# A change to a kernel

A Trainium2 kernel in raw Bass. Each change is traced through the code before it is run; then its result is given, and at the end why.

## The inputs

The reference program's inputs, by name, type and shape:

~~~text
x: float32 [64, 128, 256]
ctx_1024: float32 [64, 128, 256]
g_xattn: float32 [2]
g_ffn: float32 [2]
L0_xattn_W_qkv: float32 [256, 768]
L0_xattn_W_proj: float32 [256, 256]
L0_xattn_b_proj: float32 [256]
L0_ffn_router_w: float32 [8, 256]
L0_ffn_w1: float32 [8, 256, 1024]
L0_ffn_b1: float32 [8, 1024]
L0_ffn_w2: float32 [8, 1024, 256]
L0_ffn_b2: float32 [8, 256]
L1_xattn_wq: float32 [256, 256]
L1_xattn_wk: float32 [256, 256]
L1_xattn_wv: float32 [256, 256]
L1_xattn_wo: float32 [256, 256]
L1_ffn_gate_W: float32 [256, 4]
L1_ffn_gate_b: float32 [4]
L1_ffn_W1: float32 [4, 256, 256]
L1_ffn_b1: float32 [4, 256]
L1_ffn_g1: float32 [4, 256]
L1_ffn_be1: float32 [4, 256]
L1_ffn_W2: float32 [4, 256, 256]
L1_ffn_b2: float32 [4, 256]
L1_ffn_g2: float32 [4, 256]
L1_ffn_be2: float32 [4, 256]
~~~

## The kernel

This version passes the check below. Parts that the changes do not touch are left out, as marked.

~~~python
from contextlib import ExitStack
import concourse.bass as bass
from concourse import mybir
P = 128
ALU = mybir.AluOpType
ACT = mybir.ActivationFunctionType
AX_X = mybir.AxisListType.X
F32 = mybir.dt.float32
F32R = mybir.dt.float32r
BF16 = mybir.dt.bfloat16
I32 = mybir.dt.int32
U32 = mybir.dt.uint32
LN_EPS = 1e-5
class At:
    def __init__(self, pair, off, span=2):
        if isinstance(pair, int):
            pair, off = 0, span * pair + off
        self.pair, self.off, self.span = pair, off, span
    def __add__(self, n):
        return At(self.pair, self.off + n, self.span)
    def __sub__(self, n):
        return At(self.pair, self.off - n, self.span)
    @property
    def known(self):
        return isinstance(self.pair, int)
    @property
    def begun(self):
        return not self.known or self.off >= 0
    @property
    def at_edge(self):
        return self.known and self.off >= 0
    @property
    def parity(self):
        return self.off % 2
    def times(self, n, plus=0):
        return self.pair * (self.span * n) + (self.off * n + plus)
    def ring(self, count, n, plus=0):
        assert self.known or self.span % count == 0
        return self.pair * (self.span // count * n) + ((self.off // count) * n + plus)
    def within(self, count):
        return not self.known or 0 <= self.off < count
class Signal:
    def __init__(self, sem, per=1, base=0):
        self.sem, self.per, self.base = sem, per, base
    def after(self, batches):
        return Signal(self.sem, self.per, self.base + batches * self.per)
    def of(self, b):
        return self.sem
    def at(self, b, nth=None):
        return b.times(self.per, self.base + (self.per if nth is None else nth))
# ... lines 51 to 55 left out
    def of(self, b):
        return self.sems[b.off % len(self.sems)]
    def at(self, b):
        return b.ring(len(self.sems), 16 * self.per, self.base + 16 * self.per)
def run_steps(eng, count, lead, tail, warm, step, span=2, start=None):
# ... lines 61 to 65 left out
    last = (count - lead) // span * span
    for s in range(-lead if start is None else start, first):
        step(At(0, s, span))
    with eng.Fori(first // span, last // span) as turn:
        for n in range(span):
            step(At(turn, n, span))
    for s in range(last, count + tail):
        step(At(0, s, span))
def flamingo_gated(nc, x, ctx_in, consts, gates, wq, wk, wv, wp, b_proj, router, w1_0, b1_0, w2_0, b2_0,
                   gate_w, gate_w_first, w1_1, w1_first_1, b2_1, g1_1, be1_1, w2_1, g2_1, be2_1, out):
    B, S, D = x.shape
    C = D // P
    H = 16
    DH = D // H
# ... lines 80 to 89 left out
    E1 = w1_1.shape[2]
    SOFT = float(DH) ** -0.5
# ... lines 92 to 101 stand in the diff
    F_AFTER = 67
    FIRST_WEIGHTS, FIRST_SPLIT, SPLIT_PARTS = 1, 5, 8
    assert E0 * CAP // P % ZERO_PARTS == 0
    es = ExitStack()
    with es:
        def sb(name, shape, dt=F32):
            return es.enter_context(nc.sbuf_tensor(name, shape, dt))
# ... lines 109 to 114 left out
        x1_d = nc.dram_tensor("x1_d", (B, S, D), F32, kind="Internal").ap()
# ... lines 116 to 119 left out
        ps = es.enter_context(nc.psum_tensor("ps", [P, 8, 512], F32))
        scores = ps[:, 0:4, :]
        b4, b5, b6, b7 = (ps[:, n, :] for n in (4, 5, 6, 7))
        cst = sb("cst", [P, consts.shape[1]])
# ... lines 124 to 134 left out
        at = 288
# ... lines 136 to 138 left out
        ones_r = sb("ones_r", [P, P], F32R)
        tri = sb("tri", [P, P], BF16)
        ones_bf = sb("ones_bf", [P, P], BF16)
        g_in = sb("g_in", [P, 4])
        g_t = sb("g_t", [P, 4])
# ... lines 144 to 150 stand in the diff
        onehot = sb("onehot", [P, CH + 1, E0], BF16)
        slot_all = sb("slot_all", [P, B], I32)
        wgt_all = sb("wgt_all", [P, B])
        w_q = sb("w_q", [P, C, D])
        w_k = sb("w_k", [P, C, D])
        wk_lo = sb("wk_lo", [P, C, D], F32R)
        wk_hi = sb("wk_hi", [P, C, D], F32R)
        w_vp = sb("w_vp", [P, C, D])
        wv_hi = sb("wv_hi", [P, C, D], F32R)
        wv_lo = sb("wv_lo", [P, C, D], F32R)
        wp_hi = sb("wp_hi", [P, C, D], F32R)
        wp_lo = sb("wp_lo", [P, C, D], F32R)
        bp_g = sb("bp_g", [P, D])
        w_r = sb("w_r", [P, C, E0])
# ... lines 165 to 171 stand in the diff
        y_in = psb("y_in", [P, 4, D])
        slot_in = psb("slot_in", [P, 4, 1], I32)
        rows8 = psb("rows8", [P, 8, D])
        x2 = xh2 = rows8
        st1 = psb("st1", [P, 6])
        mv1 = psb("mv1", [P, 2])
        rs1 = psb("rs1", [P, 2])
        xh = psb("xh", [P, D])
        x_t = psb("x_t", [P, C, P])
        x2_t = psb("x2_t", [P, C, P])
        q_in = psb("q_in", [P, 4, 2, P])
        k_in = psb("k_in", [P, 2, 2, 2, P])
        q_r = psb("q_r", [P, 2, 2, P], F32R)
        qm = psb("qm", [P, 2, 2, 2, P])
        km_r = psb("km_r", [P, 2, 2, 2, P], F32R)
        prob_t = psb("prob_t", [P, H, P])
        o_pad = psb("o_pad", [P, 4, P])
        rden = psb("rden", [P, H])
        o_n = psb("o_n", [P, H, DH])
# ... lines 191 to 193 left out
        x1 = psb("x1", [P, 4, D])
# ... lines 195 to 321 left out
        attention = signals(
            "", {},
            dict(slot_read=1, x2_done=1, n1_stats=2, n1_rstd=2, xh_done=1, x_turned=1, x_t_done=1, q_done=1, q_out=2, k_done=1, k_out=1, c_hi_done=1, c_lo_done=1,
                 km_done=1, qm_done=1, v_done=1, v_out=1, s1_done=1, max_done=1, max_turned=1, nmax_done=1, s2_done=1, exp_done=1,
                 av_done=1, o_pad_done=1, o1_done=1, o_norm=2, o2_done=1, o_t_done=2, o_lo_done=1, pr_done=1, res_biased=1, x1_done=1,
# ... lines 327 to 366 left out
        def row(t, b):
            if b.known:
                return t[b.off]
            return t[bass.ds(b.times(1), 1)].rearrange("a p n -> p (a n)")
        block = es.enter_context(nc.Block())
        @block.sync
        def _(sp):
# ... lines 374 to 397 left out
            def layer1_weights():
                sp.wait_ge(s_padded, 3)
                for dst, src in ((w1f, w1_1), (w2f, w2_1), (gw_in, gate_w), (gw_first, gate_w_first), (w1_first, w1_first_1), (b2_raw, b2_1), (g1_in, g1_1),
                                 (be1_in, be1_1), (g2_in, g2_1), (be2_in, be2_1)):
                    sp.dma_start(dst[0:E1] if dst is be2_in else dst[:], src).then_inc(s_fw, 16)
            def attention_weights(n):
                for dst, src in ((w_q, wq), (w_k, wk), (w_vp, wv)):
                    sp.dma_start(dst[:], src[n]).then_inc(s_w[n], 16)
            def fstep(s):
                b = s + 4
                if b.within(B):
                    if (b - 8).begun:
                        sp.wait_ge(f["summed"].of(b - 8), f["summed"].at(b - 8))
                    if s.known and s.off < B + TAIL[1] - F_AFTER:
                        sp.wait_ge(y1["x1_stored"].of(b), y1["x1_stored"].at(b))
                    sp.dma_start(x3[:, b.off % 8, :], row(x3_d, b)).then_inc(f["x3_came"].of(b), 16)
                b = s - 4
                if b.within(B):
                    sp.wait_ge(f["mix"].of(b), f["mix"].at(b))
                    sp.dma_start(row(out, b), x4[:, b.parity, :]).then_inc(f["x4_stored"].of(b), 16)
            for n in range(2):
# ... lines 419 to 421 left out
                if n == 0:
                    sp.dma_start(bp_g[:], b_proj).then_inc(s_bp, 16)
                x_src = x if n == 0 else x1_d
                dst_d = x1_d if n == 0 else x3_d
                def step(s):
                    if n == 0 and s.known and s.off == FIRST_WEIGHTS:
# ... lines 428 to 439 stand in the diff
                            sp.wait_ge(y["c_lo_done"].of(e - 3), y["c_lo_done"].at(e - 3))
                        for t in range(2):
                            b = e + t
                            sp.dma_start(c_t[:, e.off // 2 % 2, :, t, :], row(ctx_in, b).rearrange("p (c k) -> p c k", c=C))\
                                .then_inc(y["c_came"].of(b), 16)
                    b = s - 5
                    if b.within(B):
                        sp.wait_ge(y["x1_done"].of(b), y["x1_done"].at(b))
                        sp.dma_start(row(dst_d, b), x1[:, b.off % 4, :]).then_inc(y["x1_stored"].of(b), 16)
# ... lines 449 to 457 left out
                    if n == 1 and s.known and s.off >= F_AFTER - 4:
                        fstep(At(0, s.off - F_AFTER))
# ... lines 460 to 462 left out
                run_steps(sp, B, LEAD, TAIL[n], WARM, step, None)
                for b in range(B - 4, B):
                    sp.wait_ge(y["x1_stored"].of(At(0, b)), y["x1_stored"].at(At(0, b)))
# ... lines 466 to 497 left out
        def _(pool):
# ... lines 499 to 505 left out
            def fstep(s):
# ... lines 507 to 539 left out
                if b.within(B):
# ... lines 541 to 543 left out
                    nc.gpsimd.tensor_tensor(u2s[:], u2g[:, b.parity, 0:2, :], u2g[:, b.parity, 2:4, :], ALU.add).then_inc(f["halved"].sem, 1)
                b = s - 2
                if b.within(B):
                    pool.wait_ge(f["halved"].of(b), f["halved"].at(b))
                    nc.gpsimd.tensor_tensor(u2t[:], u2s[:, 0, :], u2s[:, 1, :], ALU.add).then_inc(f["summed"].sem, 1)
                    pool.wait_ge(f["summed"].of(b), f["summed"].at(b, 1))
                    nc.gpsimd.tensor_tensor(rest[:, b.parity, :], u2t[:], x3[:, b.off % 8, :], ALU.add).then_inc(f["summed"].sem, 1)
                b = s - 3
                if b.within(B):
# ... lines 553 to 556 left out
                    nc.gpsimd.tensor_tensor(x4[:, b.parity, :], rest[:, b.parity, :], mixed[:, b.parity, :], ALU.add).then_inc(f["mix"].sem, 1)
            for n in range(2):
                y = sy[n]
                def masked(dst, src):
                    return nc.gpsimd.tensor_tensor(dst, src.unsqueeze(2).to_broadcast([P, 2, 2, P]),
                                                   head_mask.unsqueeze(1).unsqueeze(3).to_broadcast([P, 2, 2, P]), ALU.mult)
                def rstd(stats, mv, rs, steps, b):
                    pool.wait_ge(stats.of(b), stats.at(b))
                    if (b - 1).begun:
                        pool.wait_ge(steps.of(b - 1), steps.at(b - 1))
                    nc.gpsimd.tensor_tensor(rs[:, 0:1], mv[:, 1:2], eps, ALU.add).then_inc(steps.sem, 1)
# ... lines 568 to 574 stand in the diff
                        rstd(y["n1_stats"], mv1, rs1, y["n1_rstd"], b)
                    b = s - 5
                    if n == 0 and b.within(B):
# ... lines 578 to 584 stand in the diff
                        nc.gpsimd.tensor_copy(slot_in[:, b.off % 4, :], token(slot_all, b)).then_inc(y["slot_read"].sem, 1)
                        pool.wait_ge(y["slot_read"].of(b), y["slot_read"].at(b))
                        if not b.known:
# ... lines 588 to 592 left out
                    b = s - 1
                    if n == 0 and b.within(B):
# ... lines 595 to 601 stand in the diff
                        pool.wait_ge(y["o_t_done"].of(b), y["o_t_done"].at(b))
                        if (b - 2).begun:
                            pool.wait_ge(y["pr_done"].of(b - 2), y["pr_done"].at(b - 2))
                        nc.gpsimd.tensor_tensor(o_lo[:, b.parity], o_t[:, b.parity], o_hi[:, b.parity], ALU.subtract)\
                            .then_inc(y["o_lo_done"].sem, 1)
                    b = s
                    if b.within(B):
                        if (b - 2).begun:
                            pool.wait_ge(y["s1_done"].of(b - 2), y["s1_done"].at(b - 2))
                        pool.wait_ge(y["k_out"].of(b), y["k_out"].at(b))
                        masked(km_r[:, b.parity], k_in[:, b.off // 2 % 2, :, b.off % 2, :]).then_inc(y["km_done"].sem, 1)
                        if (b - 2).begun:
                            pool.wait_ge(y["s2_done"].of(b - 2), y["s2_done"].at(b - 2))
                        pool.wait_ge(y["q_out"].of(b), y["q_out"].at(b, 1))
                        masked(qm[:, b.parity], q_in[:, b.off % 4]).then_inc(y["qm_done"].sem, 1)
                    e = s + 2
                    if e.off % 2 == 0 and e.within(B):
                        r = e.off // 2 % 3
                        pool.wait_ge(y["c_hi_done"].of(e + 1), y["c_hi_done"].at(e + 1))
                        nc.gpsimd.tensor_tensor(c_lo[:, r], c_t[:, e.off // 2 % 2], c_hi[:, r], ALU.subtract)\
                            .then_inc(y["c_lo_done"].sem, 2)
# ... lines 623 to 644 left out
        def _(act):
# ... lines 646 to 650 left out
            def fstep(s):
# ... lines 652 to 683 left out
                if b.within(B):
# ... lines 685 to 687 left out
                    nc.scalar.activation(gw8_t[0:E1, b.parity, :], ps[0:E1, 1, 0:P], ACT.Copy).then_inc(f["gw_t_done"].sem, 1)
# ... lines 689 to 699 left out
            for n in range(2):
                y = sy[n]
                act.wait_ge(s_w[n], 48)
# ... lines 703 to 723 stand in the diff
                            act.wait_ge(y["q_done"].of(b - 1), y["q_done"].at(b - 1))
                        nc.scalar.activation(x_t[:].rearrange("p a k -> p (a k)"), b7[:, P:P + D], ACT.Copy)\
                            .then_inc(y["x_t_done"].sem, 1)
                    b = s - 4
                    if b.within(B):
# ... lines 729 to 733 left out
                        nc.scalar.activation(o_t[:, b.parity].rearrange("p a k -> p (a k)"), b4[:, 0:D], ACT.Copy).then_inc(y["o_t_done"].sem, 1)
                        nc.scalar.activation(o_hi[:, b.parity].rearrange("p a k -> p (a k)"), b4[:, 0:D], ACT.Copy).then_inc(y["o_t_done"].sem, 1)
                    b = s - 3
                    if b.within(B):
                        act.wait_ge(y["av_done"].of(b), y["av_done"].at(b))
# ... lines 739 to 744 stand in the diff
                        act.wait_ge(y["c_came"].of(e), y["c_came"].at(e))
                        act.wait_ge(y["c_came"].of(e + 1), y["c_came"].at(e + 1))
                        if (e - 5).begun:
                            act.wait_ge(y["v_done"].of(e - 5), y["v_done"].at(e - 5))
                        nc.scalar.activation(c_hi[:, r].rearrange("p c t k -> p (c t k)"),
                                             c_t[:, e.off // 2 % 2].rearrange("p c t k -> p (c t k)"), ACT.Copy).then_inc(y["c_hi_done"].sem, 2)
                    b = s - 6
                    if n == 0 and b.within(B):
                        act.wait_ge(y["x2_turned"].of(b), y["x2_turned"].at(b))
# ... lines 754 to 769 stand in the diff
                        if (b - 1).begun:
                            act.wait_ge(y["av_done"].of(b - 1), y["av_done"].at(b - 1))
                        nc.scalar.activation(prob_t[:].rearrange("p a k -> p (a k)"), scores.rearrange("p a k -> p (a k)"),
# ... lines 773 to 781 left out
                    if n == 0 and s.known and FIRST_SPLIT <= s.off < FIRST_SPLIT + SPLIT_PARTS:
                        k = s.off - FIRST_SPLIT
                        cols = slice(k * 4096 // SPLIT_PARTS, (k + 1) * 4096 // SPLIT_PARTS)
                        act.wait_ge(z["w_came"].of(At(0, 0)), z["w_came"].at(At(0, 0)))
                        nc.scalar.activation(w_hl[:, 0, 0, cols], w_raw0[:, cols], ACT.Copy)\
                            .then_inc(s_first_hi if k < SPLIT_PARTS - 1 else z["wh_done"].sem, 1 if k < SPLIT_PARTS - 1 else PARTS)
                    if n == 1 and s.off == LAST_SPLIT:
                        act.wait_ge(s_fw, 16 * 10)
                        nc.scalar.activation(be2_in[0:E1], be2_in[0:E1], ACT.Copy, scale=g_t[0:E1, 3:4]).then_inc(s_fset, 1)
                    if n == 1 and s.off == LAST_SPLIT + 12:
                        act.wait_ge(s_fset2, 8)
                        nc.scalar.activation(w1_hi[:, 0], w1f[:, 0], ACT.Copy).then_inc(s_fset, 1)
                    if n == 1 and s.off == LAST_SPLIT + 13:
                        act.wait_ge(s_fset2, 9)
                        nc.scalar.activation(w1_hi[:, 1], w1f[:, 1], ACT.Copy).then_inc(s_fset, 1)
                        nc.scalar.activation(gw_hl[:, :, 0, :], gw_in[:], ACT.Copy).then_inc(s_fset, 1)
# ... lines 798 to 851 left out
        def _(pe):
# ... lines 853 to 855 left out
            def fstep(s):
# ... lines 857 to 865 left out
                if b.within(B):
# ... lines 867 to 869 left out
                    for half in range(2):
                        dst = ps[:, 2 + half, :]
                        two = slice(2 * half, 2 * half + 2)
# ... lines 873 to 907 left out
                    mm.then_inc(f["x_turned"].sem, 1)
# ... lines 909 to 938 left out
            for n in range(2):
# ... lines 940 to 955 left out
                    mm.then_inc(y["s2_done"].sem, 1)
                def max_scores(b):
# ... lines 958 to 970 left out
                    mm.then_inc(y["s1_done"].sem, 1)
                def step(s):
# ... lines 973 to 983 left out
                    if b.within(B):
                        p = b.parity
                        pe.wait_ge(y["v_out"].of(b), y["v_out"].at(b))
                        pe.wait_ge(y["exp_done"].of(b), y["exp_done"].at(b))
                        if (b - 2).begun:
                            pe.wait_ge(y["x1_done"].of(b - 2), y["x1_done"].at(b - 2))
                        elif (b - 1).begun:
                            pe.wait_ge(y["o_pad_done"].of(b - 1), y["o_pad_done"].at(b - 1))
# ... lines 992 to 998 stand in the diff
                    if n == 0 and b.within(B):
                        pe.wait_ge(y["xh2_done"].of(b), y["xh2_done"].at(b))
                        if (b + 2).within(B):
                            pe.wait_ge(y["o_t_done"].of(b + 2), y["o_t_done"].at(b + 2))
# ... lines 1003 to 1025 stand in the diff
                    b = s - 2
                    if b.within(B):
                        pe.wait_ge(y["nmax_done"].of(b), y["nmax_done"].at(b))
                        scores_turned(b)
                    b = s - 3
                    if b.within(B):
# ... lines 1032 to 1034 left out
                        elif (b - 1).begun:
# ... lines 1036 to 1039 left out
                    if n == 0:
                        counts = (s - 10).off % CH == 0 and (s - 10).within(B)
                        routes = (s - 6).within(B)
                        if (counts or routes) and not (s - 3).within(B):
                            if (s - 5).within(B):
                                pe.wait_ge(y["x1_done"].of(s - 5), y["x1_done"].at(s - 5))
                            else:
                                pe.wait_ge(y["lg_read"].of(s - 7), y["lg_read"].at(s - 7))
                        if counts:
                            c = chunk(s - 10)
                            pe.wait_ge(y["top_steps"].of(c), y["top_steps"].at(c))
                            pe.matmul(b6[:, 272:272 + 5 * E0], tri[:], onehot[:].rearrange("p t e -> p (t e)"),
                                      start=True, stop=False, skip_group_check=True)
                            for j in range(CH):
                                mm = pe.matmul(b6[:, 272 + (j + 1) * E0:272 + 5 * E0], ones_bf[:],
# ... lines 1055 to 1057 left out
                        if routes:
                            b = s - 6
                            pe.wait_ge(y["x2_t_done"].of(b), y["x2_t_done"].at(b))
                            for c in range(C):
# ... lines 1062 to 1068 stand in the diff
                            pe.wait_ge(y["nmax_done"].of(b - 2), y["nmax_done"].at(b - 2))
                        for c in range(C):
                            mm = pe.transpose(b7[:, (1 + c) * P:(2 + c) * P], xh[:, c * P:(c + 1) * P], ident)
                        mm.then_inc(y["x_turned"].sem, 1)
                    b = s - 4
                    if b.within(B):
                        pe.wait_ge(y["o_lo_done"].of(b), y["o_lo_done"].at(b))
                        if not (b + 1).within(B):
                            pe.wait_ge(y["x1_done"].of(b - 1), y["x1_done"].at(b - 1))
                        if b.known and b.off == 0:
                            pe.wait_ge(s_wp[n], 3)
                        for c in range(C):
                            for ot, w in ((o_hi, wp_hi), (o_hi, wp_lo), (o_lo, wp_hi)):
# ... lines 1082 to 1110 stand in the diff
                        pe.wait_ge(y["exp_done"].of(At(0, B - 1)), y["exp_done"].at(At(0, B - 1)))
                    if n == 1 and s.known and s.off >= F_AFTER - 4:
                        fstep(At(0, s.off - F_AFTER))
                run_steps(pe, B, LEAD, TAIL[n], WARM, step, None)
                if n == 0:
# ... lines 1116 to 1124 left out
                    turn(At(0, 0))
                    for n_g in range(NH):
                        g = At(0, n_g)
# ... lines 1128 to 1160 left out
        def _(dve):
# ... lines 1162 to 1184 left out
            def out_of_psum(b, half):
                if (b - 2).begun:
                    dve.wait_ge(f["halved"].of(b - 2), f["halved"].at(b - 2))
                two = slice(2 * half, 2 * half + 2)
                nc.vector.tensor_tensor(u2g[:, b.parity, two, :].rearrange("p e n -> p (e n)"), ps[:, 6 + half, :],
                                        g2_in[:, two, :].rearrange("p e n -> p (e n)"), ALU.mult).then_inc(f["u_done"].sem, 1)
            def fstep(s):
# ... lines 1192 to 1249 left out
                if b.within(B):
# ... lines 1251 to 1253 left out
                    nc.vector.bn_stats(fst[:], x3[:, b.off % 8, :]).then_inc(f["st"].sem, 1)
# ... lines 1255 to 1259 left out
                    nc.vector.tensor_scalar(fmv[:, 1:2], fmv[:, 1:2], eps, None, ALU.add).then_inc(f["st"].sem, 1)
                    nc.vector.tensor_scalar(fmv[:, 0:1], fmv[:, 0:1], -1.0, None, ALU.mult).then_inc(f["st"].sem, 1)
# ... lines 1262 to 1268 left out
            for n in range(2):
                y = sy[n]
                dve.wait_ge(s_wv[n], 2)
                nc.vector.tensor_tensor(wv_lo[:], w_vp[:], wv_hi[:], ALU.subtract).then_inc(s_wv[n], 1)
                nc.vector.tensor_tensor(wk_lo[:], w_k[:], wk_hi[:], ALU.subtract).then_inc(s_wv[n], 1)
                def step(s):
                    b = s - 1
                    if b.within(B):
                        if (b - 2).begun:
                            dve.wait_ge(y["max_turned"].of(b - 2), y["max_turned"].at(b - 2))
# ... lines 1279 to 1291 stand in the diff
                        dve.wait_ge(y["n2_rstd"].of(b), y["n2_rstd"].at(b))
                        if (b - 8).begun:
                            dve.wait_ge(y["scattered"].of(b - 8), y["scattered"].at(b - 8))
                        nc.vector.tensor_scalar(xh2[:, b.off % 8, :], x1[:, b.off % 4, :], mv2[:, 0:1], rs2[:, 1:2], ALU.subtract, ALU.mult)\
                            .then_inc(y["xh2_done"].sem, 1)
                    b = s - 1
                    if b.within(B):
                        dve.wait_ge(y["max_turned"].of(b), y["max_turned"].at(b))
                        if (b - 2).begun:
                            dve.wait_ge(y["s2_done"].of(b - 2), y["s2_done"].at(b - 2))
                        nc.vector.tensor_tensor(nmax_x[:, b.parity], b7[:, 0:P].unsqueeze(1).to_broadcast([P, 4, P]),
                                                row_mask.unsqueeze(2).to_broadcast([P, 4, P]), ALU.mult).then_inc(y["nmax_done"].sem, 1)
                    b = s - 12
                    if n == 0 and b.off % CH == 0 and b.within(B):
# ... lines 1306 to 1309 left out
                        nc.vector.tensor_scalar(posc[:], pos[:], float(CAP), -1.0, ALU.min, ALU.add).then_inc(st.sem, 1)
# ... lines 1311 to 1313 left out
                        nc.vector.tensor_scalar(far[:], kept[:], -FAR, FAR, ALU.mult, ALU.add).then_inc(st.sem, 1)
                        nc.vector.tensor_tensor(slot_f[:], ecap[:], posc[:], ALU.add).then_inc(st.sem, 1)
                        dve.wait_ge(st.of(c), st.at(c, 7))
                        nc.vector.scalar_tensor_tensor(out=token(wgt_all, b, CH), in0=p8[:], scalar=g_t[:, 2:3], in1=kept[:],
                                                       op0=ALU.mult, op1=ALU.mult).then_inc(st.sem, 1)
                        dve.wait_ge(st.of(c), st.at(c, 9))
                        nc.vector.tensor_copy(token(slot_all, b, CH), slot_f[:]).then_inc(st.sem, 1)
                        nc.vector.tensor_tensor(slot_s[:, c.parity, :], slot_f[:], far[:], ALU.add).then_inc(st.sem, 1)
                        dve.wait_ge(st.of(c), st.at(c, 12))
                    b = s - 11
                    if n == 0 and b.off % CH == 0 and b.within(B):
# ... lines 1325 to 1327 left out
                        nc.vector.tensor_tensor(cumsel[:], cum[:], onehot[:, 0:CH, :], ALU.mult).then_inc(st.sem, 1)
                        dve.wait_ge(st.of(c), st.at(c, 1))
                        nc.vector.tensor_reduce(pos[:], cumsel[:], AX_X, ALU.add).then_inc(st.sem, 1)
# ... lines 1331 to 1344 stand in the diff
                        nc.vector.bn_aggr(mv1[:], st1[:]).then_inc(y["n1_stats"].sem, 1)
                    b = s - 3
                    if b.within(B):
# ... lines 1348 to 1351 left out
                        nc.vector.reciprocal(rden[:].unsqueeze(2), o_q[:, :, DH:DH + 1]).then_inc(y["o_norm"].sem, 1)
                        dve.wait_ge(y["o_norm"].of(b), y["o_norm"].at(b, 1))
                        nc.vector.tensor_tensor(o_n[:], o_q[:, :, 0:DH], rden[:].unsqueeze(2).to_broadcast([P, H, DH]), ALU.mult)\
# ... lines 1355 to 1358 left out
                    if n == 0 and b.off % CH == 0 and b.within(B):
# ... lines 1360 to 1363 left out
                        nc.vector.tensor_tensor(cum[:], b6[:, 272:272 + CH * E0].rearrange("p (t e) -> p t e", e=E0),
                                                base[:].unsqueeze(1).to_broadcast([P, CH, E0]), ALU.add).then_inc(y["cum_read"].sem, 1)
                        dve.wait_ge(y["cum_read"].of(c), y["cum_read"].at(c, 1))
                        nc.vector.tensor_tensor(base[:], b6[:, 272 + CH * E0:272 + 5 * E0], base[:], ALU.add).then_inc(y["cum_read"].sem, 1)
                    b = s - 6
                    if n == 0 and b.within(B):
                        dve.wait_ge(y["lg_done"].of(b), y["lg_done"].at(b))
                        nc.vector.tensor_copy(lg[:, b.off % CH, :], b6[:, 256:256 + E0]).then_inc(y["lg_read"].sem, 1)
                    b = s - 4
                    if b.within(B):
                        dve.wait_ge(y["pr_done"].of(b), y["pr_done"].at(b))
                        if n == 0:
# ... lines 1376 to 1389 stand in the diff
                        nc.vector.bn_stats(st2[:], x1[:, b.off % 4, :]).then_inc(y["n2_stats"].sem, 1)
                        dve.wait_ge(y["n2_stats"].of(b), y["n2_stats"].at(b, 1))
# ... lines 1392 to 1395 left out
                    if n == 0 and b.off % CH == 0 and b.within(B):
# ... lines 1397 to 1403 left out
                        nc.vector.tensor_tensor(diff[:], lg[:], top[:].unsqueeze(2).to_broadcast([P, CH, E0]), ALU.subtract).then_inc(st.sem, 1)
                        dve.wait_ge(st.of(c), st.at(c, 2))
                        nc.vector.scalar_tensor_tensor(out=firsts[:], in0=diff[:], scalar=0.0,
                                                       in1=rev_e.unsqueeze(1).to_broadcast([P, CH, E0]),
                                                       op0=ALU.is_ge, op1=ALU.mult).then_inc(st.sem, 1)
# ... lines 1409 to 1591 left out
    B = i["x"].shape[0]
# ... lines 1593 to 1643 left out
~~~

## The check

Each version is built for the chip and then run in the instruction-level simulator with its race detector on. The run must end, and the outputs must be finite and agree with the reference within bounds. A version can fail by a data race, a semaphore race, a deadlock, NaN or inf, wrong values, a read of memory that it has not written, or a refusal by the build. The simulator fills memory that was never written with NaN and refuses most reads of bytes that still belong to an earlier tile.

## Change 1, to the kernel above

~~~diff
--- before.py
+++ after.py
@@ -92,10 +92,10 @@
     HP = 4
     FAR = float(1 << 20)
     assert S == P and C == 2 and DH == 16 and CAP % G == 0 and B % 8 == 0
-    LEAD, TAIL, WARM, SPAN = 4, (13, 6), 16, 8
+    LEAD, TAIL, WARM, SPAN = 5, (13, 6), 16, 8
     CH = 4
-    ATTENTION_WORDS = 20480
-    QK_AT, PROB_AT = 9998, 14606
+    ATTENTION_WORDS = 21504
+    QK_AT, PROB_AT = 11022, 15630
     PARTS = 4
     ZERO_PARTS = 12
     LAST_WEIGHTS, LAST_SPLIT = 2, 7
@@ -144,7 +144,7 @@
         zeros = sb("zeros", [P, D])
         pool_tick = sb("pool_tick", [1, 1])
         dve_tick = sb("dve_tick", [1, 1])
-        v_aug = sb("v_aug", [P, 2, H, 32])
+        v_aug = sb("v_aug", [P, 4, H, 32])
         nmax = sb("nmax", [P, 2, 4, 32])
         nmax_x = sb("nmax_x", [P, 2, 4, P], F32R)
         base = sb("base", [P, E0])
@@ -165,7 +165,7 @@
         phase = es.enter_context(ExitStack())
         def psb(name, shape, dt=F32):
             return phase.enter_context(nc.sbuf_tensor(name, shape, dt))
-        x_in = psb("x_in", [P, 8, D])
+        x_in = psb("x_in", [P, 12, D])
         c_t = psb("c_t", [P, 2, C, 2, P])
         c_lo = psb("c_lo", [P, 3, C, 2, P], F32R)
         c_hi = psb("c_hi", [P, 3, C, 2, P], F32R)
@@ -428,12 +428,12 @@
                         weights(At(0, 0))
                     if n == 1 and s.known and s.off == LAST_WEIGHTS:
                         layer1_weights()
-                    b = s + 3
+                    b = s + 4
                     if b.within(B):
                         free = y["x1_done"] if n == 0 else y["x2_done"]
-                        if (b - 8).begun:
-                            sp.wait_ge(free.of(b - 8), free.at(b - 8))
-                        sp.dma_start(x_in[:, b.off % 8, :], row(x_src, b)).then_inc(y["x_came"].of(b), 16)
+                        if (b - 12).begun:
+                            sp.wait_ge(free.of(b - 12), free.at(b - 12))
+                        sp.dma_start(x_in[:, b.off % 12, :], row(x_src, b)).then_inc(y["x_came"].of(b), 16)
                     e = s + 3
                     if e.off % 2 == 0 and e.within(B):
                         if (e - 3).begun:
@@ -568,7 +568,7 @@
                     pool.wait_ge(steps.of(b), steps.at(b, 1))
                     nc.gpsimd.tensor_tensor(rs[:, 1:2], rs[:, 0:1], neg_half, ALU.pow).then_inc(steps.sem, 1)
                 def step(s):
-                    b = s + 1
+                    b = s + 2
                     if b.within(B):
                         if (b - 1).begun:
                             pool.wait_ge(y["xh_done"].of(b - 1), y["xh_done"].at(b - 1))
@@ -578,7 +578,7 @@
                         if (b - 1).begun:
                             pool.wait_ge(y["xh2_done"].of(b - 1), y["xh2_done"].at(b - 1))
                         rstd(y["n2_stats"], mv2, rs2, y["n2_rstd"], b)
-                    b = s + 4
+                    b = s + 5
                     if n == 1 and b.within(B):
                         if (b - 4).begun:
                             pool.wait_ge(y["x2_done"].of(b - 4), y["x2_done"].at(b - 4))
@@ -595,7 +595,7 @@
                         pool.wait_ge(y["xh_done"].of(b), y["xh_done"].at(b))
                         if b.known and b.off == 0:
                             pool.wait_ge(s_bias, 1)
-                        nc.gpsimd.tensor_tensor(x_in[:, b.off % 8, :], x_in[:, b.off % 8, :], bp_g[:], ALU.add)\
+                        nc.gpsimd.tensor_tensor(x_in[:, b.off % 12, :], x_in[:, b.off % 12, :], bp_g[:], ALU.add)\
                             .then_inc(y["res_biased"].sem, 1)
                     b = s - 4
                     if b.within(B):
@@ -703,21 +703,17 @@
                 nc.scalar.activation(wk_hi[:], w_k[:], ACT.Copy).then_inc(s_wv[n], 1)
                 nc.scalar.activation(wv_hi[:], w_vp[:], ACT.Copy).then_inc(s_wv[n], 1)
                 def step(s):
-                    e = s
-                    if e.off % 2 == 0 and e.within(B):
-                        act.wait_ge(y["k_done"].of(e + 1), y["k_done"].at(e + 1))
-                        if (e - 3).begun:
-                            act.wait_ge(y["s2_done"].of(e - 3), y["s2_done"].at(e - 3))
-                            act.wait_ge(y["km_done"].of(e - 3), y["km_done"].at(e - 3))
-                        nc.scalar.activation(k_in[:, e.off // 2 % 2].rearrange("p m t k -> p (m t k)"), b5, ACT.Copy).then_inc(y["k_out"].sem, 2)
-                    e = s - 3
-                    if e.off % 2 == 0 and e.within(B):
-                        act.wait_ge(y["v_done"].of(e + 1), y["v_done"].at(e + 1))
-                        if (e - 1).begun:
-                            act.wait_ge(y["av_done"].of(e - 1), y["av_done"].at(e - 1))
-                        nc.scalar.activation(v_aug[:, :, :, 0:DH], b5.rearrange("p (t h d) -> p t h d", t=2, h=H),
-                                             ACT.Copy).then_inc(y["v_out"].sem, 2)
                     b = s
+                    if b.within(B):
+                        act.wait_ge(y["q_done"].of(b), y["q_done"].at(b))
+                        if (b - 4).begun:
+                            act.wait_ge(y["qm_done"].of(b - 4), y["qm_done"].at(b - 4))
+                        nc.scalar.activation(q_in[:, b.off % 4].rearrange("p a k -> p (a k)"), b5[:, 0:2 * P], ACT.Copy).then_inc(y["q_out"].sem, 1)
+                        if (b - 2).begun:
+                            act.wait_ge(y["s1_done"].of(b - 2), y["s1_done"].at(b - 2))
+                        nc.scalar.activation(q_r[:, b.parity].rearrange("p a k -> p (a k)"), b5[:, 0:2 * P], ACT.Copy)\
+                            .then_inc(y["q_out"].sem, 1)
+                    b = s + 1
                     if b.within(B):
                         act.wait_ge(y["x_turned"].of(b), y["x_turned"].at(b))
                         if (b - 1).begun:
@@ -739,6 +735,21 @@
                         if (b - 1).begun:
                             act.wait_ge(y["o1_done"].of(b - 1), y["o1_done"].at(b - 1))
                         nc.scalar.activation(o_pad[:].rearrange("p a k -> p (a k)"), b6, ACT.Copy).then_inc(y["o_pad_done"].sem, 1)
+                    e = s
+                    if e.off % 2 == 0 and e.within(B):
+                        act.wait_ge(y["k_done"].of(e + 1), y["k_done"].at(e + 1))
+                        if (e - 3).begun:
+                            act.wait_ge(y["s2_done"].of(e - 3), y["s2_done"].at(e - 3))
+                            act.wait_ge(y["km_done"].of(e - 3), y["km_done"].at(e - 3))
+                        nc.scalar.activation(k_in[:, e.off // 2 % 2].rearrange("p m t k -> p (m t k)"), b5, ACT.Copy).then_inc(y["k_out"].sem, 2)
+                    e = s - 1
+                    if e.off % 2 == 0 and e.within(B):
+                        act.wait_ge(y["v_done"].of(e + 1), y["v_done"].at(e + 1))
+                        if (e - 3).begun:
+                            act.wait_ge(y["av_done"].of(e - 3), y["av_done"].at(e - 3))
+                        two = slice(2 * (e.off // 2 % 2), 2 * (e.off // 2 % 2) + 2)
+                        nc.scalar.activation(v_aug[:, two, :, 0:DH], b5.rearrange("p (t h d) -> p t h d", t=2, h=H),
+                                             ACT.Copy).then_inc(y["v_out"].sem, 2)
                     e = s + 2
                     if e.off % 2 == 0 and e.within(B):
                         r = e.off // 2 % 3
@@ -754,16 +765,6 @@
                         if (b - 1).begun:
                             act.wait_ge(y["lg_done"].of(b - 1), y["lg_done"].at(b - 1))
                         nc.scalar.activation(x2_t[:].rearrange("p a k -> p (a k)"), b4[:, 0:D], ACT.Copy).then_inc(y["x2_t_done"].sem, 1)
-                    b = s
-                    if b.within(B):
-                        act.wait_ge(y["q_done"].of(b), y["q_done"].at(b))
-                        if (b - 4).begun:
-                            act.wait_ge(y["qm_done"].of(b - 4), y["qm_done"].at(b - 4))
-                        nc.scalar.activation(q_in[:, b.off % 4].rearrange("p a k -> p (a k)"), b5[:, 0:2 * P], ACT.Copy).then_inc(y["q_out"].sem, 1)
-                        if (b - 2).begun:
-                            act.wait_ge(y["s1_done"].of(b - 2), y["s1_done"].at(b - 2))
-                        nc.scalar.activation(q_r[:, b.parity].rearrange("p a k -> p (a k)"), b5[:, 0:2 * P], ACT.Copy)\
-                            .then_inc(y["q_out"].sem, 1)
                     b = s - 2
                     if b.within(B):
                         act.wait_ge(y["s2_done"].of(b), y["s2_done"].at(b))
@@ -992,7 +993,7 @@
                         for r in range(H):
                             j, g = r // 4, r % 4
                             h = 8 * (g // 2) + 2 * j + g % 2
-                            mm = pe.matmul(b6[32 * g:32 * g + 32, j * P:(j + 1) * P], v_aug[:, p, h, :], prob_t[:, r, :],
+                            mm = pe.matmul(b6[32 * g:32 * g + 32, j * P:(j + 1) * P], v_aug[:, b.off % 4, h, :], prob_t[:, r, :],
                                            start=True, stop=True, tile_position=(0, 32 * g))
                         mm.then_inc(y["av_done"].sem, 1)
                     b = s - 6
@@ -1003,23 +1004,33 @@
                         for c in range(C):
                             mm = pe.transpose(b4[:, c * P:(c + 1) * P], xh2[:, b.off % 8, c * P:(c + 1) * P], ident)
                         mm.then_inc(y["x2_turned"].sem, 1)
-                    b = s
-                    if b.within(B):
-                        pe.wait_ge(y["x_t_done"].of(b), y["x_t_done"].at(b))
-                        if b.off % 2 == 0:
-                            pe.wait_ge(y["k_out"].of(b + 1), y["k_out"].at(b + 1))
-                        elif (b - 2).begun:
-                            pe.wait_ge(y["v_out"].of(b - 2), y["v_out"].at(b - 2))
-                        else:
-                            pe.wait_ge(y["q_out"].of(b - 1), y["q_out"].at(b - 1))
+                    if s.within(B):
+                        pe.wait_ge(y["q_out"].of(s), y["q_out"].at(s))
+                    e = s
+                    if e.off % 2 == 0 and e.within(B):
+                        r = e.off // 2 % 3
+                        pe.wait_ge(y["c_lo_done"].of(e + 1), y["c_lo_done"].at(e + 1))
                         for m in range(C):
                             for c in range(C):
-                                mm = pe.matmul(b5[:, m * P:(m + 1) * P], w_q[:, c, m * P:(m + 1) * P], x_t[:, c, :],
-                                               start=(c == 0), stop=(c == C - 1))
-                        mm.then_inc(y["q_done"].sem, 1)
+                                for w, ct in ((wk_hi, c_hi), (wk_hi, c_lo), (wk_lo, c_hi)):
+                                    mm = pe.matmul(b5[:, m * 2 * P:(m + 1) * 2 * P], w[:, c, m * P:(m + 1) * P],
+                                                   ct[:, r, c].rearrange("p t k -> p (t k)"),
+                                                   start=(c == 0 and w is wk_hi and ct is c_hi), stop=(c == C - 1 and w is wk_lo))
+                            mm.then_inc(y["k_done"].sem, 1)
+                    e = s - 1
+                    if e.off % 2 == 0 and e.within(B):
+                        r = e.off // 2 % 3
+                        for t in range(2):
+                            for c in range(C):
+                                for ct, w in ((c_hi, wv_hi), (c_hi, wv_lo), (c_lo, wv_hi)):
+                                    mm = pe.matmul(b5[:, t * D:(t + 1) * D], ct[:, r, c, t, :], w[:, c, :],
+                                                   start=(c == 0 and ct is c_hi and w is wv_hi), stop=(c == C - 1 and ct is c_lo))
+                            mm.then_inc(y["v_done"].sem, 1)
                     b = s - 1
                     if b.within(B):
                         pe.wait_ge(y["max_done"].of(b), y["max_done"].at(b))
+                        if (b + 2).within(B):
+                            pe.wait_ge(y["x_t_done"].of(b + 2), y["x_t_done"].at(b + 2))
                         if not (b + 1).within(B):
                             pe.wait_ge(y["nmax_done"].of(b - 1), y["nmax_done"].at(b - 1))
                         pe.transpose(b7[:, 0:P], nmax[:, b.parity].rearrange("p j r -> p (j r)"), ident).then_inc(y["max_turned"].sem, 1)
@@ -1062,7 +1073,7 @@
                                 mm = pe.matmul(b6[:, 256:256 + E0], x2_t[:, c, :], w_r[:, c, :],
                                                start=(c == 0), stop=(c == C - 1))
                             mm.then_inc(y["lg_done"].sem, 1)
-                    b = s + 1
+                    b = s + 2
                     if b.within(B):
                         pe.wait_ge(y["xh_done"].of(b), y["xh_done"].at(b))
                         if (b - 2).begun:
@@ -1082,29 +1093,18 @@
                                 mm = pe.matmul(b6[:, 0:D], ot[:, b.parity, c, :], w[:, c, :],
                                                start=(c == 0 and ot is o_hi and w is wp_hi), stop=(c == C - 1 and ot is o_lo))
                         mm.then_inc(y["pr_done"].sem, 1)
-                    if s.off >= 0 and (s.off % 2 == 0 or (s + 1).within(B)):
-                        last = s if s.within(B) else At(0, B - 1)
-                        pe.wait_ge(y["q_out"].of(last), y["q_out"].at(last))
-                    e = s + 1
-                    if e.off % 2 == 0 and e.within(B):
-                        r = e.off // 2 % 3
-                        pe.wait_ge(y["c_lo_done"].of(e + 1), y["c_lo_done"].at(e + 1))
+                    b = s + 1
+                    if b.within(B):
+                        pe.wait_ge(y["x_t_done"].of(b), y["x_t_done"].at(b))
+                        if s.off >= 0 and s.off % 2 == 0:
+                            pe.wait_ge(y["k_out"].of(s + 1), y["k_out"].at(s + 1))
+                        elif s.off > 0:
+                            pe.wait_ge(y["v_out"].of(s), y["v_out"].at(s))
                         for m in range(C):
                             for c in range(C):
-                                for w, ct in ((wk_hi, c_hi), (wk_hi, c_lo), (wk_lo, c_hi)):
-                                    mm = pe.matmul(b5[:, m * 2 * P:(m + 1) * 2 * P], w[:, c, m * P:(m + 1) * P],
-                                                   ct[:, r, c].rearrange("p t k -> p (t k)"),
-                                                   start=(c == 0 and w is wk_hi and ct is c_hi), stop=(c == C - 1 and w is wk_lo))
-                            mm.then_inc(y["k_done"].sem, 1)
-                    e = s - 2
-                    if e.off % 2 == 0 and e.within(B):
-                        r = e.off // 2 % 3
-                        for t in range(2):
-                            for c in range(C):
-                                for ct, w in ((c_hi, wv_hi), (c_hi, wv_lo), (c_lo, wv_hi)):
-                                    mm = pe.matmul(b5[:, t * D:(t + 1) * D], ct[:, r, c, t, :], w[:, c, :],
-                                                   start=(c == 0 and ct is c_hi and w is wv_hi), stop=(c == C - 1 and ct is c_lo))
-                            mm.then_inc(y["v_done"].sem, 1)
+                                mm = pe.matmul(b5[:, m * P:(m + 1) * P], w_q[:, c, m * P:(m + 1) * P], x_t[:, c, :],
+                                               start=(c == 0), stop=(c == C - 1))
+                        mm.then_inc(y["q_done"].sem, 1)
                     if n == 1 and s.known and s.off == F_AFTER - 1:
                         pe.wait_ge(s_fset, 5)
                         pe.wait_ge(s_fset2, 27)
@@ -1279,13 +1279,13 @@
                         dve.wait_ge(y["s1_done"].of(b), y["s1_done"].at(b))
                         nc.vector.tensor_reduce(nmax[:, b.parity, :, 0:4], scores.rearrange("p a (r k) -> p a r k", k=P),
                                                 AX_X, ALU.max, negate=True).then_inc(y["max_done"].sem, 1)
-                    b = s + 1
+                    b = s + 2
                     if b.within(B):
                         dve.wait_ge(y["n1_rstd"].of(b), y["n1_rstd"].at(b))
                         if (b - 1).begun:
                             dve.wait_ge(y["x_turned"].of(b - 1), y["x_turned"].at(b - 1))
-                        src = x_in if n == 0 else x2
-                        nc.vector.tensor_scalar(xh[:], src[:, b.off % 8, :], mv1[:, 0:1], rs1[:, 1:2], ALU.subtract, ALU.mult)\
+                        src = x_in[:, b.off % 12, :] if n == 0 else x2[:, b.off % 8, :]
+                        nc.vector.tensor_scalar(xh[:], src, mv1[:, 0:1], rs1[:, 1:2], ALU.subtract, ALU.mult)\
                             .then_inc(y["xh_done"].sem, 1)
                     b = s - 5
                     if n == 0 and b.within(B):
@@ -1331,14 +1331,14 @@
                         nc.vector.tensor_scalar(ecap[:], first[:], -float(CAP), float(E0 * CAP), ALU.mult, ALU.add).then_inc(st.sem, 1)
                         dve.wait_ge(y["ex_done"].of(c), y["ex_done"].at(c))
                         nc.vector.tensor_reduce(den8[:], ex8[:], AX_X, ALU.add).then_inc(st.sem, 1)
-                    b = s + 2
+                    b = s + 3
                     if b.within(B):
                         dve.wait_ge(y["x_came"].of(b), y["x_came"].at(b))
-                        src = x_in
+                        src = x_in[:, b.off % 12, :]
                         if n == 1:
-                            src = x2
+                            src = x2[:, b.off % 8, :]
                             dve.wait_ge(y["x2_done"].of(b), y["x2_done"].at(b))
-                        nc.vector.bn_stats(st1[:], src[:, b.off % 8, :]).then_inc(y["n1_stats"].sem, 1)
+                        nc.vector.bn_stats(st1[:], src).then_inc(y["n1_stats"].sem, 1)
                         dve.wait_ge(y["n1_stats"].of(b), y["n1_stats"].at(b, 1))
                         if not b.known:
                             carrier()
@@ -1376,14 +1376,14 @@
                             dve.wait_ge(y["res_biased"].of(b), y["res_biased"].at(b))
                         if (b - 4).begun:
                             dve.wait_ge(y["x1_stored"].of(b - 4), y["x1_stored"].at(b - 4))
-                        res = x_in if n == 0 else x2
-                        nc.vector.tensor_tensor(x1[:, b.off % 4, :], b6[:, 0:D], res[:, b.off % 8, :], ALU.add).then_inc(y["x1_done"].sem, 1)
-                    b = s + 3
+                        res = x_in[:, b.off % 12, :] if n == 0 else x2[:, b.off % 8, :]
+                        nc.vector.tensor_tensor(x1[:, b.off % 4, :], b6[:, 0:D], res, ALU.add).then_inc(y["x1_done"].sem, 1)
+                    b = s + 4
                     if n == 1 and b.within(B):
                         dve.wait_ge(y["x_came"].of(b), y["x_came"].at(b))
                         dve.wait_ge(y["y_came"].of(b), y["y_came"].at(b))
                         nc.vector.scalar_tensor_tensor(out=x2[:, b.off % 8, :], in0=y_in[:, b.off % 4, :], scalar=token(wgt_all, b),
-                                                       in1=x_in[:, b.off % 8, :], op0=ALU.mult, op1=ALU.add).then_inc(y["x2_done"].sem, 1)
+                                                       in1=x_in[:, b.off % 12, :], op0=ALU.mult, op1=ALU.add).then_inc(y["x2_done"].sem, 1)
                     b = s - 4
                     if n == 0 and b.within(B):
                         dve.wait_ge(y["x1_done"].of(b), y["x1_done"].at(b))
~~~

### Trace

1. Hunks in the diff's order.
 - Constants: LEAD 4→5; ATTENTION_WORDS, QK_AT and PROB_AT each +1024.
 - `v_aug` 2→4 batches; `x_in` 8→12 slots.
 - sync: the x load moves to `s + 4`, slot `% 12`, with its release at `b - 12`.
 - gpsimd: `rstd` (n1) at `s + 2`; the n == 1 gather at `s + 5`; bias add on slot `% 12`.
 - scalar: q copies first; x_t copy at `s + 1`; k copy unchanged in step but placed later; v copy at `e = s - 1` into `v_aug[:, two]`.
 - tensor: AV reads `v_aug[:, b.off % 4]`; k at `e = s`, v at `e = s - 1`, q at `b = s + 1`, all in bank b5; a new `x_t_done` wait before the b7 max transpose; x transposes at `s + 2`.
 - vector: xh at `s + 2`, bn_stats at `s + 3`, x2 at `s + 4`; `% 12` residual.

2. Layout. x_in 12·256 = 3072 words, c_t 1024, c_lo and c_hi 1536 each, y_in 1024, slot_in 4, rows8 2048, st1/mv1/rs1 10, xh/x_t/x2_t 768. The sum is 11022, the new QK_AT. Adding q_in 1024, k_in 1024, q_r 512, qm 1024 and km_r 1024 gives 15630, the new PROB_AT. The growth of x_in is 1024 words, matching ATTENTION_WORDS. v_aug grows by 2·16·32·4 = 4096 bytes outside the phase. The whole SBUF total cannot be formed from the printed lines.

3. Does `% 12` agree with a rolled loop of 8? The calls pass `None` as span, and `// None` cannot run, so lines 61 to 65 must handle it. Uses such as `s.off == LAST_SPLIT + 12` without `known`, and the existing rings of 3 for c_hi, only make sense with absolute offsets. The ring of 12 then gives batch 0 slot 0, batch 12 slot 0, batch 63 slot 3, the same in load, stats, xh, bias and residual. The load of batch 12 at s = 8 waits for `free.at(0)`, which in layer 0 is x1_done(0), issued by vector at s = 4. That slot closes.

4. v_aug ring. For e = 4 the slots are `2 * (4 // 2 % 2)` = 0, so 0:2; e = 6 gives 2:4. AV reads `b.off % 4`, so batch 5 reads slot 1. The write for e = 4 waits for av_done(1), which covers batches 0 and 1. Columns 16 to 31 of each slot are filled by a line left out; whether it covers four batches is not printed.

5. Bank b5. At s = 0: tensor waits q_out(0) (value 2), then writes k for 0 and 1. The q of batch 1 waits `k_out(s + 1)`, which the scalar copy for e = 0 supplies with its increment of 2. At s = 1: wait q_out(1), write v for e = 0; q of batch 2 waits `v_out(1)`, also an increment of 2. At s = -1 neither branch applies and q(0) meets an untouched b5. The copies and matmuls on b5 alternate through these waits, so no two engines meet there. The Trainium skill's PSUM page demands this by bank × quadrant, and these waits meet it.

6. Bank b7 carries the max transpose in columns 0:128 and the x transposes in 128:384. The new wait `x_t_done` of `b + 2` with b = s - 1 is x_t_done(s + 1), a scalar copy at step s of x_turned(s + 1), which tensor issued at step s - 1. It needs q_done(s), also from step s - 1. That wait is satisfiable.

7. The x transposes themselves are now `b = s + 2`, followed by the unchanged lines `if (b - 2).begun:` and `pe.wait_ge(y["nmax_done"].of(b - 2), y["nmax_done"].at(b - 2))`. Before, b - 2 was s - 1; now it is s. Who makes nmax_done(s)? Vector does so under `b = s - 1`, so at its step s + 1, after `dve.wait_ge(y["max_turned"].of(b), ...)`. max_turned(s) comes from tensor's `b = s - 1` block, so at tensor's step s + 1.

 By hand, layer 0:
 - s = -2: b = 0, b - 2 = -2, `begun` false, no wait.
 - s = -1: b = 1, b - 2 = -1, no wait.
 - s = 0: b = 2, b - 2 = 0, `begun` true. Tensor waits nmax_done ≥ 0·1 + 1 = 1.
 - The increment to 1 needs vector's step 1 with b = 0, which needs max_turned(0) = 1.
 - max_turned(0) is `pe.transpose(b7[:, 0:P], nmax...)` with s - 1 = 0, so s = 1, behind tensor's step-0 wait in the same stream.

8. Can another increment free it? `nmax_done=1` is declared with one increment per batch, and the only printed one is on the `nmax_x` multiplication. At s = 0 the max block has b = -1, which `within` rejects, so no max_turned has been issued. B is a multiple of 8, so batch 2 is always within. Relative speed of the engines does not matter, since the second event lies behind the first in tensor's own program order. The circle is tensor step 0 → vector nmax(0) → tensor step 1.

9. The remaining moved reads, briefly. The xh write at `s + 2` waits x_turned(b - 1) = x_turned(s + 1), issued by tensor one step earlier. `rstd` at `s + 2` uses stats made at `s + 3` one step earlier on vector, and waits xh_done(s + 1). The statistics' overwrite of mv1 has its guard in vector's waits for `n1_rstd` of s + 2 and for its own `n1_stats`.

10. x2 in layer 1 now writes batch s + 4 into slot `% 8`, just after vector read batch s - 4 from the same slot as residual. At s = 4, batches 8 and 0 share slot 0. The residual read is the earlier instruction on the same engine; the Trainium skill describes a held start after the pipeline empties and exceptions to it, and speaks of stale reads rather than this direction. This stays a possible weakness, in layer 1 only.

11. Ranking. The wait of step 7 is met in layer 0 at tensor step 0, before any layer 1 event, and cannot be satisfied on any schedule. The possible hazard in step 10 and the unprinted v_aug fill lie later: the first AV is for batch 0 and needs scores that come after step 0. The forecast is that tensor stalls at the x transposes of batch 2, the other engines stop behind it, and the run ends in a deadlock.

Verdict before the run: it deadlocks (chance of passing: 3 in 100).

### Result

The version failed with a data race.

~~~text
PsumBankConflict: PSUM bank conflict (core 0): PE WRITE(ps) and the earlier Activation READ(ps) both use PSUM bank 7, partitions 0-31, and nothing orders them: the earlier instruction is Activation instruction #6 and engine PE is only synchronized with Activation instructions through #5.
Prior Instruction I-7500 : ACT Activation wait:S[x_turned]>=1 out=[dt.float32@x_t_set:[[256, 128], [1, 256]]] in=[dt.float32@ps_set+3712:[[4096, 128], [1, 256]], 0, 1, 0] func=ActivationFunctionType.Copy  update:S[x_t_done]++1
Current Instruction I-13794 :  PE Matmult wait:S[xh_done]>=2 out=[dt.float32@ps_set+3712:[[4096, 128], [1, 128]]] in=[dt.float32@cst_set:[[431, 128], [1, 128]], dt.float32@xh_set:[[256, 128], [1, 128]]] start_tensor_calc=True stop_tensor_calc=True is_transpose=True tile_size=(128, 128) tile_position=(0, 0) 
~~~

## Trying a fix

At s = -1 tensor's transposes of batch 1 (`xh_done` >= 2) overwrite bank 7 while the scalar copy of batch 0 (`x_turned` >= 1) may still read it. Formerly q at `b = s` waited `x_t_done` before the transposes of s + 1; now q follows them, and the new `x_t_done` wait in the max block starts only at s = 1. So the transposes need `x_t_done` of b - 1 themselves.

Moving them to `s + 2` also leaves two `nmax_done` offsets stale: b - 2 is step 7's deadlock, hence b - 3, and the max block's tail guard must test b + 2, since no transposes precede batch B - 2 there. Step 10's `x2` slot loses its old distance too: `x1_done` of b - 8 supplies the order.

~~~diff
--- before.py
+++ after.py
@@ -1032,5 +1032,5 @@
                         if (b + 2).within(B):
                             pe.wait_ge(y["x_t_done"].of(b + 2), y["x_t_done"].at(b + 2))
-                        if not (b + 1).within(B):
+                        if not (b + 2).within(B):
                             pe.wait_ge(y["nmax_done"].of(b - 1), y["nmax_done"].at(b - 1))
                         pe.transpose(b7[:, 0:P], nmax[:, b.parity].rearrange("p j r -> p (j r)"), ident).then_inc(y["max_turned"].sem, 1)
@@ -1077,6 +1077,8 @@
                     if b.within(B):
                         pe.wait_ge(y["xh_done"].of(b), y["xh_done"].at(b))
-                        if (b - 2).begun:
-                            pe.wait_ge(y["nmax_done"].of(b - 2), y["nmax_done"].at(b - 2))
+                        if (b - 1).begun:
+                            pe.wait_ge(y["x_t_done"].of(b - 1), y["x_t_done"].at(b - 1))
+                        if (b - 3).begun:
+                            pe.wait_ge(y["nmax_done"].of(b - 3), y["nmax_done"].at(b - 3))
                         for c in range(C):
                             mm = pe.transpose(b7[:, (1 + c) * P:(2 + c) * P], xh[:, c * P:(c + 1) * P], ident)
@@ -1383,4 +1385,6 @@
                         dve.wait_ge(y["x_came"].of(b), y["x_came"].at(b))
                         dve.wait_ge(y["y_came"].of(b), y["y_came"].at(b))
+                        if (b - 8).begun:
+                            dve.wait_ge(y["x1_done"].of(b - 8), y["x1_done"].at(b - 8))
                         nc.vector.scalar_tensor_tensor(out=x2[:, b.off % 8, :], in0=y_in[:, b.off % 4, :], scalar=token(wgt_all, b),
                                                        in1=x_in[:, b.off % 12, :], op0=ALU.mult, op1=ALU.add).then_inc(y["x2_done"].sem, 1)
~~~

At step s the transposes now wait for `x_t_done` of s + 1, whose copy needs only `x_turned` of s + 1 and `q_done` of s, both from tensor's step s - 1. `nmax_done` of s - 1 follows a max transpose already issued. Vector's wait for `x1_done` of s - 4 names its own earlier instruction. No wait closes a circle. The left-out fill of four `v_aug` batches, the moved layout and semaphore rings may still hide a fault, so passing is likelier than not. Chance of passing: 66 in 100.

The patched version passed the check.

The pass confirms that the race is gone; the patched version was not run on a chip. The patch cures the fault and keeps the change's stage moves; from s = 1 the `x_t_done` wait repeats the max block's. "must test b + 2" is false: `max_done` of b already follows `nmax_done` of b - 1 in vector's stream. "needs only" is false too: scalar's q copies come first, with `qm_done` and `s1_done`.

## Why change 1 failed

The rule is the message's and that of the Trainium skill's PSUM page: two engines on one bank and quadrant need an order between them, reads included. The old order lasted only while q stood between the copy and the next transposes; `xh_done` follows the transpose of the batch before, not its copy.

A chip would be exposed too: an overlap raises `PSUM_COLLISION` and mostly spoils the read.

The trace in hindsight. Step 6 stopped too soon. It closed on "That wait is satisfiable", testing the new `x_t_done` wait for deadlock but not for what it protects on the first trips. Its guard is `b = s - 1`, so it is absent at s = -1 and s = 0. Step 7 even listed "s = -1: b = 1, b - 2 = -1, no wait", which is true of `nmax_done`, but did not ask what else orders those transposes after the copy of batch 0. Looking there for the reader of `b7[:, P:P + D]` and for `x_t_done` of batch 0 in tensor's stream would have shown the gap.

The deadlock of steps 7 and 8 holds by the code, and `b - 3` removes it, but no run shows it. Step 11 ranked it first although the race lies one step earlier, at s = -1.

Step 10's weakness is closed in the patched version by the `x1_done` wait for `b - 8`; no run shows whether the check would have refused the version without it. Step 5's "untouched b5" cannot hold for layer 1, whose q(0) comes after layer 0 has used the bank.

To carry over. When a pipeline stage is moved a step earlier, or past another block in the same stream, list the waits that the old position inherited and check on every step, lead-in and tail included, that the other engines' earlier accesses to the reused buffer or bank are still ordered before it. A replacement wait inside a block that starts at a later step does not cover the steps before it.
